# A change to a kernel

A Trainium2 kernel in raw Bass. Each change is traced through the code before it is run; then its result is given, and at the end why.

## The inputs

From the reference program:

~~~python
kernel_name = 'mk_gnn_resnorm_d2_gnn_r32_673f43'
_drawn_inputs = setup_inputs
def setup_inputs(seed: int=0):
    np.random.seed(seed)
    _w = jnp.asarray
    def _rec_inputs():
        import jax
        import jax.numpy as jnp
        _gk = jax.random.key(seed)
        x = 0.5001 + 0.2887 * jax.random.normal(jax.random.fold_in(_gk, 1), (3125, 128), jnp.float32)
        _s = jax.random.randint(jax.random.fold_in(_gk, 2), (50000,), 0, 3125, jnp.int32)
        _d = jax.random.randint(jax.random.fold_in(_gk, 3), (50000,), 0, 3125, jnp.int32)
        _loop = jnp.arange(3125, dtype=jnp.int32)
        src = jnp.concatenate([_s, _d, _loop])
        dst = jnp.concatenate([_d, _s, _loop])
        _o = jnp.argsort(dst, stable=True)
        src = src[_o]
        dst = dst[_o]
        edge_type_9 = jax.random.randint(jax.random.fold_in(_gk, 12), (103125,), 0, 9, jnp.int32)
        return (x, src, dst, edge_type_9)
    x, src, dst, edge_type_9 = _rec_inputs()
    def _L0_gnn_setup():
        import jax, jax.numpy as jnp
        import numpy as np
        N_NODES = 50000
        HIDDEN = 128
        N_REL = 9
        N_LAYERS = 3
        N_EDGES = 18750
        key = jax.random.key(seed)
        k1, k2, k3, k4, k5 = jax.random.split(key, 5)
        edge_index = jax.random.randint(k1, (2, N_EDGES), 0, N_NODES, dtype=jnp.int64 if jax.config.jax_enable_x64 else jnp.int32)
        edge_type = jax.random.randint(k2, (N_EDGES,), 0, N_REL, dtype=edge_index.dtype)
        embeddings = jax.random.uniform(k3, (N_NODES, HIDDEN), dtype=jnp.float32)
        weights = jax.random.uniform(k4, (N_LAYERS, N_REL, HIDDEN, HIDDEN), dtype=jnp.float32)
        biases = jax.random.uniform(k5, (N_LAYERS, N_REL, HIDDEN), dtype=jnp.float32)
        return {'edge_index': edge_index, 'edge_type': edge_type, 'embeddings': embeddings, 'weights': weights, 'biases': biases}
    _L0_gnn_all = _L0_gnn_setup()
    _L0_gnn_in = {k: v for k, v in _L0_gnn_all.items() if k in ('weights', 'biases')}
    del _L0_gnn_all
    def _L1_gnn_setup():
        import jax, jax.numpy as jnp
        import numpy as np
        N_NODES = 1250
        N_EDGES = 20000
        D_FEAT = 128
        key = jax.random.key(seed)
        k1, k2, k3, k4 = jax.random.split(key, 4)
        x = jax.random.normal(k1, (N_NODES, D_FEAT), dtype=jnp.float32)
        beta = jax.random.uniform(k2, (1,), dtype=jnp.float32)
        row = jax.random.randint(k3, (N_EDGES,), 0, N_NODES)
        col = (row + 1 + jax.random.randint(k4, (N_EDGES,), 0, N_NODES - 1)) % N_NODES
        edge_index = jnp.stack([row, col]).astype(jnp.int64)
        return {'x': x, 'beta': beta, 'edge_index': edge_index}
    _L1_gnn_all = _L1_gnn_setup()
    _L1_gnn_in = {k: v for k, v in _L1_gnn_all.items() if k in ('beta',)}
    del _L1_gnn_all
    return {'x': x, 'src': src, 'dst': dst, 'edge_type_9': edge_type_9, 'L0_gnn_weights': _L0_gnn_in['weights'], 'L0_gnn_biases': _L0_gnn_in['biases'], 'L1_gnn_beta': _L1_gnn_in['beta']}
def setup_inputs(seed=0):
    import zlib
    import numpy as np
    out = dict(_drawn_inputs(seed))
    spreads = {}
    factors = {}
    for name, (base, spread) in spreads.items():
        noise = np.random.default_rng([zlib.crc32(name.encode()), seed]).standard_normal(out[name].shape)
        drawn = base * np.exp(spread * noise) if base else spread * noise
        out[name] = jnp.asarray(drawn.astype(out[name].dtype))
    for name, factor in factors.items():
        out[name] = (out[name] * factor).astype(out[name].dtype)
    return out
~~~

## The kernel

This version passes the check below. Parts that the changes do not touch are left out, as marked.

~~~python
from contextlib import ExitStack
import concourse.bass as bass
from concourse import mybir
F32 = mybir.dt.float32
BF16 = mybir.dt.bfloat16
F16 = mybir.dt.float16
I32 = mybir.dt.int32
I16 = mybir.dt.int16
ALU = mybir.AluOpType
ACT = mybir.ActivationFunctionType
AX = mybir.AxisListType
P = 128
U = 8
HALF = 4
RB = 102
GR = 62
BODY = 24
PAIRS = 24
SLOTS = 4
BIG = 1.0e30
EPS = 1e-05
X0 = 6
KR = 28
KS = 14
ROW_BIT = 15
DIGIT = 11
def gnn_program(nc, x, src, dst, edge_type, weights, biases, beta, out):
    N, D = x.shape
    E = src.shape[0]
    L, R = weights.shape[0], weights.shape[1]
    NB = -(-N // P)
    NP = NB * P
    LAST = N - (NB - 1) * P
    RF = R * D
    ET = -(-E // (P * U)) * U
    FULL = E // ET
    REST = E - FULL * ET
    assert D == P and FULL == P - 1
    MB = -(-N // RB)
    NK = MB + 1
    PAD_ROW = MB * RB
    NT = -(-((E + MB * (P - 1)) // P) // BODY) * BODY
    TURNS = NT // BODY
    KW = NT + BODY
    GT = -(-E // P)
    LAP = MB - 1
    ROUNDS = GT // GR
    assert GT + LAP <= NT and ROUNDS * GR == GT and GR >= LAP + BODY and NT % PAIRS == 0 and PAIRS % SLOTS == 0
    SLOT_SHIFT = 16
    SLOT_MUL = -(-(1 << SLOT_SHIFT) // GR)
    assert GT * SLOT_MUL < 1 << 24 and all(t * SLOT_MUL >> SLOT_SHIFT == t // GR for t in range(GT))
    HN = -(-MB // SLOTS)
    TC = -(-NT // P)
    PW = P + 32
    SLO = [max(0, P * c - 32) for c in range(TC)]
    SHI = [min(GT, P * c + P) for c in range(TC)]
    assert LAP <= 32
    CP = 304
    EP = ET - CP
    HW = NT // 2
    ROW_SHIFT = 19
    ROW_MUL = -(-(1 << ROW_SHIFT) // RB)
    BLOCK_SHIFT = 10
    NINTH_SHIFT = 13
    NINTH_MUL = -(-(1 << NINTH_SHIFT) // R)
    JB = 5
    JOINT_MUL = -(-(1 << BLOCK_SHIFT) // JB)
    assert PAD_ROW * ROW_MUL < 1 << 24 and all(n * ROW_MUL >> ROW_SHIFT == n // RB for n in range(PAD_ROW + 1))
    assert all(n * NINTH_MUL >> NINTH_SHIFT == n // R for n in range(P % R * (R * NP // P) + P))
    assert all(b * JOINT_MUL >> BLOCK_SHIFT == b // JB for b in range(NB))
    assert CP <= REST and EP % KR == 0 and KR % KS == 0 and HW <= 512 and NT <= 1 << DIGIT
    assert BODY % PAIRS == 0 and BODY % U == 0 and U == 2 * SLOTS and ET <= KW and NT % SLOTS == 0
    assert R * NP < 1 << ROW_BIT and RB <= P and ROW_BIT + 7 <= 2 * DIGIT and NB % JB == 0 and PAD_ROW <= NP
    G3 = 3 * D
    XC = RF // G3
    XU = 5
    XB = 3
    XQ = NB * XC
    assert NB % XU == 0 and RF % G3 == 0
    XN = NB // XU
    BANKS = -(-NP // 512)
    assert BANKS == 7
    WIDTH = [min(512, NP - 512 * c) for c in range(BANKS)]
    CG = NB // JB
    CW = JB * RB
    assert CG <= 8 - XB and CW <= 512 and SLOTS * D <= 512
    CB = 10
    CR = 5
    CTURNS = -(-NT // CB)
    CQ = CTURNS * CB
    assert (L - 1) * TURNS < CTURNS < L * TURNS and CB % CR == 0 and CQ + CR < KW
    PARTS = [[] for _ in range(BODY)]
    for n in range(CG * CB):
        PARTS[n * BODY // (CG * CB)].append((n // CG, n % CG))
    BL = 3
    SC = BL * P
    CHUNKS = -(-NB // BL)
    SB = [min(BL, NB - BL * c) for c in range(CHUNKS)]
    SR = [min(P, MB * RB - P * (BL * c + n - 1)) for c, n in enumerate(SB)]
    SW = [P * (n - 1) + w for n, w in zip(SB, SR)]
    SK = CHUNKS * NB
    JL = 5
    SLICES = SK // JL
    VW = D + 1
    assert NB % JL == 0 and SC <= 512 and BL * VW <= 512 and SR[-1] >= LAST
    assert all(w == P for w in SR[:-1]) and SB[-1] == 1
    TO_TURN, TO_TOP, TO_SHIFT, LEAD = 2, 3, 5, NB + 7
    TO_PV, TO_OUT = LEAD + 2, LEAD + 4
    RING = 38
    assert RING >= TO_PV + 2
    table = nc.dram_tensor("scattered_edges", (P * NT, 1), I32, kind="Internal").ap()
    xt = nc.dram_tensor("x_of_type", (R * NP, D), F32, kind="Internal").ap()
    counts = nc.dram_tensor("edge_counts", (NB, P, NP), F32, kind="Internal").ap()
    absent = nc.dram_tensor("edge_absent", (NB, P, NP), BF16, kind="Internal").ap()
    with ExitStack() as ctx:
        def sb(name, shape, dt=F32):
            return ctx.enter_context(nc.sbuf_tensor(name, shape, dt))
        def sem(name):
            return ctx.enter_context(nc.semaphore(name))
# ... lines 120 to 128 left out
        iota_w = sb("iota_w", [P, RB])
        steps_down = sb("steps_down", [P, CG * P], F16)
        x0st = sb("x0st", [P, X0 - 2, 3 * D])
        arrays = sb("arrays", [P, 9, KW])
        gix, b7, tab = (arrays[:, n, :].bitcast(I32) for n in (0, 2, 3))
        rowf, wide, blk, key1, key2 = (arrays[:, n, :] for n in (1, 4, 5, 6, 7))
        blkt = arrays[:, 8, :].bitcast(I32)
        endcol = sb("endcol", [P, 1])
        ends = sb("ends", [P, MB], I32)
        betab = sb("betab", [P, 1])
        big = sb("big", [P, 1])
# ... lines 140 to 149 left out
        REGION = 26900
        region = sb("region", [P, REGION])
        used = [0]
        def part(words, dt=F32):
            a = region[:, used[0]:used[0] + words]
            used[0] += words
            assert used[0] <= REGION, used[0]
            return a if dt == F32 else a.bitcast(dt)
        eq = part(NK * ET // 2, BF16).rearrange("p (b t) -> p b t", b=NK)
        cum = part(NK * ET // 2, I16).rearrange("p (b t) -> p b t", b=NK)
        pay = part(CP * 2, I32).rearrange("p (t w) -> p t w", w=2)
        iota_s = part(NT // 2, F16)
        used[0] = MB * D
        cols = part(EP * 4)
        oh_q = part(KR * P, F16).rearrange("p (u d q) -> p u d q", u=KR, d=2)
        oh_s = part(KR * NT // 2, F16).rearrange("p (u s) -> p u s", u=KR)
        hot_q = part(KR * P // 2, F16).rearrange("p (u q) -> p u q", u=KR)
        pick = part(TC * PW).rearrange("p (c g) -> p c g", c=TC)
        wordt = part(TC * P)
        assert used[0] <= NK * ET
        keyb = blk[:, 0:ET // 2].bitcast(BF16)
        pos, posi, word = key1[:, 0:ET], blkt[:, 0:ET], key2[:, 0:ET].bitcast(I32)
        most = max(CP, EP)
        tmps = (blk[:, 0:most], wide[:, 0:most], rowf[:, 0:most], tab[:, 0:most].bitcast(F32))
        srci, dsti, typei = key1[:, 0:ET].bitcast(I32), key2[:, 0:ET].bitcast(I32), b7[:, 0:ET]
        used[0] = 0
        hn = part(MB * D)
        grow = part(GR * D)
        xst = part(XU * RF).rearrange("p (u w) -> p u w", u=XU)
        gpair = xst.rearrange("p u w -> p (u w)")[:, 0:NT].bitcast(I32)
        cl = part(CR * CG * P // 2, F16).rearrange("p (u w) -> p u w", u=CR)
        cr = part(CR * CW // 2, F16).rearrange("p (u w) -> p u w", u=CR)
        stage = part(NB * RB)
        mkst = part(NB * RB // 2, BF16)
        used[0] = 0
        unit = part(NP).rearrange("p (b d) -> p b d", b=NB)
        hA = part(NP)
        ring = part(RING * SC).rearrange("p (u w) -> p u w", u=RING)
        mk = part(3 * JL * SC // 2, BF16).rearrange("p (u j w) -> p u j w", u=3, j=JL)
        run = part(2 * SC).rearrange("p (u w) -> p u w", u=2)
        shift = part(2 * SC).rearrange("p (u w) -> p u w", u=2)
        spread = part(SC)
        ct = arrays[:, :, :].rearrange("p a w -> p (a w)")[:, 0:3 * JL * SC].rearrange("p (u j w) -> p u j w", u=3, j=JL)
        fin = wsb[:, :, :].rearrange("p r d -> p (r d)")[:, 0:NP].rearrange("p (b d) -> p b d", b=NB)
        ltri = oh[:, 0, :]
        shiftw = oh[:, 1, :]
        spots = x0st[:, :, :].rearrange("p u w -> p (u w)").bitcast(I32)
        slot_at, tile_due = spots[:, 0:NT], spots[:, NT:NT + NT // SLOTS]
        spare = oh[:, 2:8, :].rearrange("p u d -> p (u d)")
        x0 = [x0st[:, q, :] for q in range(X0 - 2)] + [spare[:, 0:G3], spare[:, G3:2 * G3]]
        iota_r = iota_w[:, 0:RB]
        ps = ctx.enter_context(nc.psum_tensor("ps", [P, 8, 512], F32))
        lane_r = ps[:, 5, 0:RB]
        lane_h = ps[:, 5, RB:RB + CG * P // 2].bitcast(F16)
        assert RB + CG * P // 2 <= 512
        s_edges = sem("s_edges")
        s_const = sem("s_const")
# ... lines 207 to 236 left out
        s_co = sem("s_co")
        s_ct = sem("s_ct")
        s_cz = sem("s_cz")
        s_cc = sem("s_cc")
        s_cm = sem("s_cm")
        s_cst = sem("s_cst")
        s_pl = sem("s_pl")
        s_un = sem("s_un")
# ... lines 245 to 263 left out
        block = ctx.enter_context(nc.Block())
        def values_of(eng, a, k, most, n, least=0):
            return nc.values_load_multi_w_load_instructions(
                a[0:1, bass.ds(k * n, n)], engines=[eng.engine], min_val=least, max_val=most)[1]
        def sums_at(k):
            return nc.values_load_multi_w_load_instructions(
                blkt[0:1, bass.ds(k * SLOTS, SLOTS)], engines=[mybir.EngineType.DVE], min_val=0, max_val=(MB - 1) * D,
                skip_runtime_bounds_check_because="blkt holds D times a group from 0 to MB - 1, made in this program")[1]
        def slots_at(k):
            return nc.values_load_multi_w_load_instructions(
                slot_at[0:1, bass.ds(k * PAIRS, PAIRS)], engines=[mybir.EngineType.PE], min_val=0, max_val=(GR - 1) * D,
                skip_runtime_bounds_check_because="slot_at holds D times a tile's number modulo GR, made in this program")[1]
        def reg_wait(eng, s, value):
            eng.wait_ge(s, value)
            eng.nop(nofuse=True)
        @block.vector
        def _(dve):
            steps = [0]
            def step(ins, mark=None):
                steps[0] += 1
                ins.then_inc(s_d, 1)
                dve.wait_ge(s_d, steps[0])
                if mark:
                    marks[mark] = steps[0]
# ... lines 288 to 343 left out
                def term(b):
                    nc_.scalar_tensor_tensor(out=tmps[b % 3][:, 0:n], in0=cum[:, b, lo:lo + n],
                                             scalar=off[:, b:b + 1], in1=eq[:, b, lo:lo + n],
                                             op0=ALU.add, op1=ALU.mult).then_inc(s_d, 1)
                    steps[0] += 1
# ... lines 349 to 390 left out
            def halves(n):
                return slice(n * HW, (n + 1) * HW)
            def plan(k):
# ... lines 394 to 423 left out
                else:
                    c = k - 13
                    w = min(P, NT - P * c)
                    nc_.tensor_scalar(pick[0:w, c, 0:SHI[c] - SLO[c]], iota_s[0:w, SLO[c]:SHI[c]], tilecol[0:w, c:c + 1],
                                      None, ALU.is_equal)
            MIDWAY = range(8, 8 + 2 * (13 + TC), 2)
            for t in range(EP):
                k = t % KR
                q, c = (cols[:, 4 * t + n:4 * t + n + 1] for n in range(2))
                if t >= KR and t % KS == 0:
                    dve.wait_ge(s_put, (t - KR) // KS + 1)
                nc_.tensor_scalar(hot_q[:, k, :], iota_s[:, 0:P], q, None, ALU.is_equal).then_inc(s_hot, 1)
                nc_.tensor_scalar(oh_s[:, k, :], iota_s, c, None, ALU.is_equal).then_inc(s_cell, 1)
                if t % 8 == 4 and t // 8 in MIDWAY:
                    plan(MIDWAY.index(t // 8))
            step(nc_.memset(hn[0:RB, :], 0.0))
# ... lines 440 to 449 left out
            def load_lanes(l):
                dve.wait_ge(s_ln, 1 + l)
            def one_hot(t):
                ins = nc_.tensor_scalar(oh[:, t % U, 0:RB], iota_r, rowf[:, t % NT:t % NT + 1], None, ALU.is_equal)
                if t % SLOTS == SLOTS - 1:
                    ins.then_inc(s_oh, 1)
            def cell_hots(q):
                nc_.tensor_scalar(cl[:, q % CR, :], lane_h, key1[:, q:q + 1], None, ALU.is_equal)
                nc_.tensor_scalar(cr[:, q % CR, :], lane_h[:, 0:CW], key2[:, q:q + 1], None, ALU.is_equal).then_inc(s_co, 1)
            dve.wait_ge(s_srt, 16)
            g, v, w = gpair[:, 0:NT], blk[:, 0:NT].bitcast(I32), tab[:, 0:NT]
# ... lines 461 to 471 left out
            step(nc_.tensor_scalar(g, g, (1 << ROW_BIT) - 1, None, ALU.bitwise_and))
            step(nc_.tensor_scalar(g, g, float(R * NP - 1), None, ALU.min))
            nc_.tensor_copy(rowf[:, NT:KW], rowf[:, 0:BODY])
            step(nc_.tensor_scalar(v, g, 7, None, ALU.arith_shift_right))
            step(nc_.tensor_scalar(w, g, P - 1, None, ALU.bitwise_and))
# ... lines 477 to 485 left out
            step(nc_.scalar_tensor_tensor(out=key2[:, 0:NT], in0=v, scalar=float(RB), in1=rowf[:, 0:NT],
                                          op0=ALU.mult, op1=ALU.add))
            step(nc_.tensor_scalar(wide[:, 0:NT], rowf[:, 0:NT], 0.0, 10000.0, ALU.min, ALU.mult))
            step(nc_.tensor_tensor(key2[:, 0:NT], key2[:, 0:NT], wide[:, 0:NT], ALU.add))
            step(nc_.tensor_scalar(wide[:, 0:NT], rowf[:, 0:NT], RB - 0.5, 10000.0, ALU.is_gt, ALU.mult))
            step(nc_.tensor_tensor(key2[:, 0:NT], key2[:, 0:NT], wide[:, 0:NT], ALU.add))
            nc_.memset(key2[:, NT:KW], -10000.0)
            nc_.memset(key1[:, NT:KW], 0.0)
            step(nc_.tensor_scalar(v, node, P - 1, None, ALU.bitwise_and))
            step(nc_.scalar_tensor_tensor(out=key1[:, 0:NT], in0=w, scalar=float(P), in1=v,
                                          op0=ALU.mult, op1=ALU.add))
            load_lanes(0)
            for q in range(CR - 1):
                cell_hots(q)
            def take_tiles(l, i, cells):
                first = NT * l
                for u in range(BODY):
                    n, t = divmod(u, SLOTS)
                    if t == 0:
                        bs = sums_at(i * (BODY // SLOTS) + n)
                        dve.wait_ge(s_used, (first + i * BODY + u) // SLOTS + 1)
                    one_hot(first + i * BODY + u + U)
                    for q, c in PARTS[u]:
                        if cells and c == 1:
                            dve.wait_ge(s_ct, i * CB + (CB * TURNS * l + q + 1))
                            cell_hots(i * CB + (CB * TURNS * l + q + CR - 1))
                    dve.wait_ge(s_add, i * BODY + (first + u + 2 * SLOTS))
                    h = hn[0:RB, bass.ds(bs[t], D)]
                    nc_.tensor_tensor(h, h, ps[0:RB, 6 + n % 2, t * D:(t + 1) * D], ALU.add).then_inc(s_add, 1)
            def take_turned(l, n, relu):
                lo, hi = SLOTS * n * RB, min(SLOTS * n + SLOTS, MB) * RB
                dve.wait_ge(s_tn, HN * (l - 1) + n + 1)
                if relu:
                    nc_.tensor_scalar(hB[:, lo:hi], ps[:, 5 + n % XB, 0:hi - lo], 0.0, None, ALU.max).then_inc(s_feat, 1)
                else:
                    nc_.tensor_copy(hB[:, lo:hi], ps[:, 5 + n % XB, 0:hi - lo]).then_inc(s_feat, 1)
            for l in range(L):
                if l:
                    for n in range(HN):
                        take_turned(l, n, True)
                    for q in range(XQ):
                        b, c, u = q // XC, q % XC, q // XC % XU
                        if c == 0 and XN * (l - 1) + b // XU:
                            dve.wait_ge(s_xd[u], 16 * (XN * (l - 1) + b // XU))
                        dve.wait_ge(s_xm, XQ * (l - 1) + q + 1)
                        nc_.tensor_tensor(xst[:, u, c * G3:(c + 1) * G3], ps[:, 5 + q % XB, 0:G3],
                                          bias[:, l * RF + c * G3:l * RF + (c + 1) * G3], ALU.add).then_inc(s_xe, 1)
                        if c == 1:
                            ins = nc_.memset(hn[0:RB, b * MB * D // NB:(b + 1) * MB * D // NB], 0.0)
                    step(ins)
                    load_lanes(l)
                full = min(TURNS, CTURNS - TURNS * l)
                for i in range(0, full):
                    take_tiles(l, i, True)
                if full < TURNS:
                    for i in range(full, TURNS):
                        take_tiles(l, i, False)
            for n in range(HN):
                take_turned(L, n, False)
            def moments(z, b):
                return nc_.bn_stats(stats[:, b, :], z[:, b, 0:D])
            def gather_moments():
                for b in range(NB):
                    ins = nc_.bn_aggr(mv[:, b, :], stats[:, b, :])
                step(ins)
            T0 = 3
            for b in range(0, NB, 4):
                n = min(4, NB - b)
                dve.wait_ge(s_t, T0 + b // 4 + 1)
                ins = nc_.tensor_tensor(nodes[:, b:b + n, 0:D], nodes[:, b:b + n, 0:D],
# ... lines 556 to 577 left out
            def keep_max(a):
                c, j = divmod(a, NB)
                w = SW[c]
                dve.wait_ge(s_ev, a + 1)
                best = run[:, c % 2, 0:w]
                if j == 0:
                    nc_.tensor_copy(best, ring[:, a % RING, 0:w]).then_inc(s_mx, 1)
                else:
                    dve.wait_ge(s_mx, a)
                    nc_.tensor_tensor(best, best, ring[:, a % RING, 0:w], ALU.max).then_inc(s_mx, 1)
            def find_top(c):
                n, w = SB[c], SR[c]
                wide_ = P if n > 1 else w
                dve.wait_ge(s_tr, c + 1)
                step(nc_.tensor_reduce(top[0:w, BL * c:BL * c + n],
                                       ps[0:w, 6, 0:n * P].rearrange("p (b m) -> p b m", b=n),
                                       AX.X, ALU.max, negate=True))
                nc_.tensor_tensor(spread[0:w, 0:n * wide_].rearrange("p (b m) -> p b m", b=n),
                                  ident[0:w, 0:wide_].unsqueeze(1).to_broadcast([w, n, wide_]),
                                  top[0:w, BL * c:BL * c + n].unsqueeze(2).to_broadcast([w, n, wide_]),
                                  ALU.mult).then_inc(s_dg, 1)
            def shifted(b):
                c, j = divmod(b, NB)
                if j == 0:
                    dve.wait_ge(s_sh, c + 1)
                s_ = ring[:, b % RING, 0:SW[c]]
                nc_.tensor_tensor(s_, s_, shift[:, c % 2, 0:SW[c]], ALU.add).then_inc(s_bs, 1)
            def weighted(b):
                c, j = divmod(b, NB)
                k = b // JL
                if b % JL == 0:
                    dve.wait_ge(s_cl[k % 3], 16 * (k // 3 + 1))
                dve.wait_ge(s_be, b + 1)
                e = ring[:, b % RING, 0:SW[c]]
                nc_.scalar_tensor_tensor(out=e, in0=e, scalar=1.0, in1=ct[:, k % 3, j % JL, 0:SW[c]],
                                         op0=ALU.min, op1=ALU.mult).then_inc(s_bw, 1)
            outs = [0]
            def sums_of(c):
                return ps[0:SR[c], 4 + c % 2, 0:SB[c] * VW].rearrange("p (t w) -> p t w", w=VW)
# ... lines 617 to 645 left out
            FULL_C = CHUNKS - 1
            for i in range(SK + LEAD + 1):
                if 1 <= i <= SK:
                    keep_max(i - 1)
                c = (i - NB - TO_TOP) // NB
                if (i - NB - TO_TOP) % NB == 0 and 0 <= c < CHUNKS:
                    find_top(c)
                if 0 <= i - LEAD < SK:
# ... lines 654 to 656 left out
                c, o = divmod(i - NB - TO_OUT, NB)
                if 0 <= c < FULL_C and o < (5 if c == FULL_C - 1 else 4):
                    finish(c, o)
            def normed(b, w=P):
                return nc_.tensor_scalar(fin[0:w, b, :], fin[0:w, b, :], mv[0:w, b, 0:1], mv[0:w, b, 1:2],
                                         ALU.subtract, ALU.mult)
            NF = BL * FULL_C
# ... lines 664 to 687 left out
        def _(sp):
# ... lines 689 to 709 left out
                sp.dma_start(xv[b * P:(b + 1) * P, 3 * c:3 * c + 3, :],
                             x0[q % X0].rearrange("p (r d) -> p r d", r=3)).then_inc(s_x0d[q % X0], 16)
            sp.wait_ge(s_d, marks["columns"])
            sp.wait_ge(s_scat, 16 * CP)
            sp.dma_start(tab[:, 0:NT], cells).then_inc(s_srt, 16)
            def pass_on(l):
                for t in range(GT):
                    sp.wait_ge(s_g[t % GR], 16 * (ROUNDS * l + t // GR + 1))
                    sp.sem_inc(s_seq, 1)
            pass_on(0)
            for l in range(1, L):
                for b in range(NB):
                    sp.wait_ge(s_xe, XB + XQ * (l - 1) + XC * (b + 1))
                    sp.dma_start(xv[b * P:(b + 1) * P, :, :],
                                 xst[:, b % XU, :].rearrange("p (r d) -> p r d", r=R)).then_inc(s_xd[b % XU], 16)
                pass_on(l)
            for u in range(XU):
                sp.wait_ge(s_xd[u], 16 * XN * (L - 1))
            sp.wait_ge(s_cst, 32 * CG * MB)
            def load_absent(k):
                if k >= 3:
                    sp.wait_ge(s_pa, JL * (k - 2))
                c, n = divmod(k, NB // JL)
                sp.dma_start(mk[:, k % 3, :, 0:SW[c]],
                             absent[JL * n:JL * n + JL, :, SC * c:SC * c + SW[c]].rearrange("j p m -> p j m"),
                             ).then_inc(s_mk[k % 3], 16)
            def load_counts(k):
                if k >= 3:
                    sp.wait_ge(s_bw, JL * (k - 2))
                c, n = divmod(k, NB // JL)
                sp.dma_start(ct[:, k % 3, :, 0:SW[c]],
                             counts[JL * n:JL * n + JL, :, SC * c:SC * c + SW[c]].rearrange("j p m -> p j m"),
                             ).then_inc(s_cl[k % 3], 16)
            for k in range(3):
                load_absent(k)
            sp.wait_ge(s_d, marks["added"])
            for k in range(3):
                load_counts(k)
            for k in range(3, 9):
                load_absent(k)
            for k in range(3, SLICES):
                if k + 6 < SLICES:
                    load_absent(k + 6)
                load_counts(k)
            for i in range(XN):
                sp.wait_ge(s_res, i + 1)
                lo, hi = i * XU, min((i + 1) * XU, NB - 1)
                sp.dma_start(out[lo * P:hi * P, :].rearrange("(b p) d -> p b d", p=P),
                             fin[:, lo:hi, :]).then_inc(s_out, 16)
# ... lines 759 to 761 left out
        def _(pool):
# ... lines 763 to 769 left out
            nc_.iota(iota_s, pattern=[[1, NT]], base=0, channel_multiplier=0,
                     allow_small_or_imprecise_dtypes=True).then_inc(s_pool, 1)
            nc_.iota(steps_down[:, :].rearrange("p (b m) -> p b m", m=P), pattern=[[P, CG], [0, P]], base=0, channel_multiplier=1,
                     allow_small_or_imprecise_dtypes=True).then_inc(s_pool, 1)
            nc_.iota(number[:, :], pattern=[[P, TC]], base=0, channel_multiplier=1,
# ... lines 775 to 792 left out
            for l in range(L):
# ... lines 794 to 799 left out
                for t in range(GT):
                    last = t + SLOTS - 1 - GR + LAP
                    if t % SLOTS == 0 and t + SLOTS - 1 >= GR:
                        pool.wait_ge(s_used, NT // SLOTS * l + last // SLOTS + 1)
                    pool.indirect_dma_start(
# ... lines 805 to 808 left out
        def _(pe):
            pe.wait_ge(s_pool, 13)
            pe.wait_ge(s_const, 112)
            def count_edges():
                pe.wait_ge(s_d, marks["counts"])
                pe.matmul(ps[:, 0, 0:NK], ltri, sm[:, 1, :], start=True, stop=True).then_inc(s_t, 1)
                pe.matmul(ps[:, 1, 0:NK], ones[:, :], sm[:, 1, :], start=True, stop=True).then_inc(s_t, 1)
            def turn_nodes(c):
                if c >= 2:
                    pe.wait_ge(s_x0c, c - 1)
                for b in range(4 * c, min(4 * c + 4, NB)):
                    mm = pe.transpose(ps[:, 2 + c % 2, (b % 4) * P:(b % 4 + 1) * P], nodes[:, b, 0:D], ident[:, :])
                mm.then_inc(s_x0t, 1)
            def first_x(b):
                pe.wait_ge(s_x0c, b // 4 + 1)
                for c in range(XC):
                    q = b * XC + c
                    if q >= 4:
                        pe.wait_ge(s_x0e, q - 3)
                    pe.matmul(ps[:, 4 + q % 4, 0:G3], ones[:, :], bias[:, c * G3:(c + 1) * G3],
                              start=True, stop=False)
                    pe.matmul(ps[:, 4 + q % 4, 0:G3], hB[:, b * P:(b + 1) * P],
                              wsb[:, 3 * c:3 * c + 3, :].rearrange("p r d -> p (r d)"),
                              start=False, stop=True).then_inc(s_x0m, 1)
            turn_nodes(0)
            for b in range(NB):
                if b % 4 == 0 and b // 4 + 1 < BANKS:
                    turn_nodes(b // 4 + 1)
                if b == 12:
# ... lines 838 to 842 left out
            for n in range(2):
                pe.matmul(ps[:, 5 + n, 0:HW], ones[0:MB - 1, :], past_t[0:MB - 1, n * HW:(n + 1) * HW],
                          start=True, stop=True)
            for n in range(2):
                pe.matmul(ps[:, 4 + 3 * n, 0:HW], shiftw[0:MB - 1, :], past_t[0:MB - 1, n * HW:(n + 1) * HW],
                          start=True, stop=True)
            for c in range(TC):
                w = min(P, NT - P * c)
                mm = pe.matmul(ps[0:w, 4, HW + c:HW + c + 1], past_t[0:MB - 1, P * c:P * c + w], shiftcol[0:MB - 1, 0:1],
                               start=True, stop=True)
            mm.then_inc(s_t, 1)
            def turn(source, ready=None):
                for b in range(NB):
                    if ready and b % 4 == 0:
                        ready(b // 4)
                    mm = pe.transpose(ps[:, b // 4, (b % 4) * P:(b % 4 + 1) * P], source(b), ident[:, :])
                    if b % 4 == 3 or b == NB - 1:
                        mm.then_inc(s_t, 1)
            pe.wait_ge(s_d, marks["totals"])
            for c in range(4):
                pe.matmul(ps[:, c, :], zerob[:, 0:P], zerob[:, :], start=True, stop=False,
                          skip_group_check=True)
            for t in range(EP):
# ... lines 866 to 868 left out
                for d in range(2):
                    for n in range(2):
                        mm = pe.matmul(ps[:, 2 * d + n, 0:HW], oh_q[:, k, d, :],
                                       oh_s[:, k, n * HW:(n + 1) * HW], start=False, stop=False,
                                       skip_group_check=True)
                if t % KS == KS - 1:
                    mm.then_inc(s_put, 1)
            for n in range(2):
                pe.matmul(ps[:, 4 + n, :], zerob[:, 0:P], zerob[:, :], start=True, stop=False, skip_group_check=True)
            pe.wait_ge(s_d, marks["words"])
            for c in range(TC):
                w = min(P, NT - P * c)
                mm = pe.transpose(ps[0:w, 6 + c // 4, c % 4 * P:(c % 4 + 1) * P], wide[:, P * c:P * c + w], ident[:, :])
                if c % 4 == 3 or c == TC - 1:
                    mm.then_inc(s_wt, 1)
            for c in range(TC):
                w = min(P, NT - P * c)
                if c % 4 == 0:
                    pe.wait_ge(s_wc, c // 4 + 1)
                for lo, hi in ((SLO[c], min(SHI[c], 512)), (max(SLO[c], 512), SHI[c])):
                    if lo < hi:
                        mm = pe.matmul(ps[:, 4 + lo // 512, lo % 512:lo % 512 + hi - lo], wordt[0:w, P * c:P * c + P],
                                       pick[0:w, c, lo - SLO[c]:hi - SLO[c]], start=False, stop=False,
                                       skip_group_check=True)
            mm.then_inc(s_pt, 1)
            pe.wait_ge(s_d, marks["rows"])
            for c in range(CG):
                pe.matmul(ps[:, c, 0:CW], zerob[:, 0:P], zerob[:, 0:CW], start=True, stop=False,
                          skip_group_check=True)
            pe.matmul(ps[:, 0, 0:RB], diag[:, P:2 * P], diag[:, P:P + RB], start=False, stop=False,
                      skip_group_check=True)
            def use_tiles(l, i, cells):
                first = NT * l
                for u in range(BODY):
                    n, t = divmod(u, SLOTS)
                    if u % PAIRS == 0:
                        at = slots_at((i * BODY + u) // PAIRS)
                        due = values_of(pe, tile_due, (i * BODY + u) // PAIRS, GT, PAIRS // SLOTS, 1)
                    if t == 0:
                        reg_wait(pe, s_seq, due[u % PAIRS // SLOTS] + GT * l)
                        pe.wait_ge(s_oh, i * (BODY // SLOTS) + (first // SLOTS + n + 1))
                        pe.wait_ge(s_add, i * BODY + (first + u + SLOTS))
                    mm = pe.matmul(ps[0:RB, 6 + n % 2, t * D:(t + 1) * D], oh[:, u % U, 0:RB], grow[:, bass.ds(at[u % PAIRS], D)],
                                   start=True, stop=True)
                    if t == SLOTS - 1:
                        mm.then_inc(s_used, 1)
                    for q, c in PARTS[u] if cells else ():
                        k = i * CB + (CB * TURNS * l + q)
                        if c == 0:
                            if q % CR == 0:
                                ready = values_of(pe, b7, k // CR, CG * (MB - 1) + 1, CR)
                            pe.wait_ge(s_co, k + 1)
                            reg_wait(pe, s_cz, ready[q % CR] + (CG - 1))
                        mm = pe.matmul(ps[:, c, 0:CW], cl[:, q % CR, c * P:(c + 1) * P], cr[:, q % CR, :],
                                       start=False, stop=False, skip_group_check=True)
                        if c == CG - 1:
                            mm.then_inc(s_ct, 1)
            def turn_steps():
                for b in range(CG):
                    mm = pe.transpose(ps[:, 5, RB + b * P // 2:RB + (b + 1) * P // 2].bitcast(BF16),
                                      steps_down[:, b * P:(b + 1) * P].bitcast(BF16), diag[:, P:2 * P])
                mm.then_inc(s_ln, 1)
            turn_steps()
            def turn_sums(l):
                pe.wait_ge(s_add, NT * l + 2 * SLOTS)
                for n in range(HN):
                    if n >= XB:
                        pe.wait_ge(s_feat, HN * (l - 1) + n - XB + 1)
                    for t in range(min(SLOTS, MB - SLOTS * n)):
                        b = SLOTS * n + t
                        mm = pe.transpose(ps[:, 5 + n % XB, t * RB:(t + 1) * RB], hn[0:RB, b * D:(b + 1) * D],
                                          ident[0:RB, 0:RB])
                    mm.then_inc(s_tn, 1)
                pe.wait_ge(s_feat, HN * l)
            for l in range(L):
                if l:
                    turn_sums(l)
                for q in range(XQ if l else 0):
                    b, c = q // XC, q % XC
                    pe.wait_ge(s_xe, XQ * (l - 1) + q + 1)
                    pe.matmul(ps[:, 5 + q % XB, 0:G3], hB[:, b * P:(b + 1) * P],
                              wsb[:, l * R + 3 * c:l * R + 3 * c + 3, :].rearrange("p r d -> p (r d)"),
                              start=True, stop=True).then_inc(s_xm, 1)
                if l:
                    pe.wait_ge(s_xe, XB + XQ * l)
                    turn_steps()
                full = min(TURNS, CTURNS - TURNS * l)
                for i in range(0, full):
                    use_tiles(l, i, True)
                if full < TURNS:
                    for i in range(full, TURNS):
                        use_tiles(l, i, False)
            pe.wait_ge(s_cz, CG + CG * MB)
            turn_sums(L)
            turn(lambda b: hB[:, b * P:(b + 1) * P])
            pe.wait_ge(s_d, marks["added"])
            turn(lambda b: unit[:, b, :], lambda c: pe.wait_ge(s_un, min(XN, (4 * c + 3) // XU + 1)))
            def scores(a):
                c, j = divmod(a, NB)
                k, w = a // JL, SW[c]
                if c == 0:
                    pe.wait_ge(s_bt, (P * j + P - 1) // 512 + 1)
                elif a == NB:
                    pe.wait_ge(s_bt, BANKS)
                if 1 <= a < 4:
                    pe.wait_ge(s_ut, a + 1)
                if a >= 4:
                    pe.wait_ge(s_ev, a - 3)
                pe.matmul(ps[:, a % 4, 0:w], hA[:, j * P:(j + 1) * P], hB[:, SC * c:SC * c + w], start=True, stop=False)
                if a % JL == 0:
                    pe.wait_ge(s_mk[k % 3], 16 * (k // 3 + 1))
                pe.matmul(ps[:, a % 4, 0:w], negi[:, :], mk[:, k % 3, j % JL, 0:w],
                          start=False, stop=True).then_inc(s_pa, 1)
            def turn_max(c):
                w = SR[c]
                pe.wait_ge(s_mx, NB * (c + 1))
                for t in range(SB[c]):
                    mm = pe.transpose(ps[0:w, 6, t * P:(t + 1) * P], run[:, c % 2, t * P:t * P + w], ident[:, :])
                mm.then_inc(s_tr, 1)
            def spread_max(c):
                pe.wait_ge(s_dg, c + 1)
                pe.matmul(ps[:, 7, 0:SW[c]], ones[0:SR[c], :], spread[0:SR[c], 0:SW[c]],
                          start=True, stop=True).then_inc(s_rp, 1)
            def weigh(b):
# ... lines 993 to 1000 left out
                for t in range(SB[c]):
                    mm = pe.matmul(ps[0:w, 4 + c % 2, t * VW:(t + 1) * VW], ring[:, b % RING, t * P:t * P + w],
                                   nodes[:, j, :], start=False, stop=(j == NB - 1), skip_group_check=True)
                mm.then_inc(s_bv, 1)
            for i in range(SK + TO_PV):
                if i < SK:
                    scores(i)
                c, o = divmod(i - NB, NB)
                if 0 <= c < CHUNKS and o == TO_TURN:
                    turn_max(c)
                if 0 <= c < CHUNKS and o == TO_SHIFT:
                    spread_max(c)
                if i >= TO_PV:
                    weigh(i - TO_PV)
        @block.scalar
        def _(act):
            def copy_turned(c):
                act.wait_ge(s_x0t, c + 1)
                n = min(4, NB - 4 * c)
                act.copy(hB[:, 4 * c * P:(4 * c + n) * P], ps[:, 2 + c % 2, 0:n * P]).then_inc(s_x0c, 1)
            copy_turned(0)
            for q in range(NB * XC):
                if q % (4 * XC) == 0 and q // (4 * XC) + 1 < BANKS:
                    copy_turned(q // (4 * XC) + 1)
                act.wait_ge(s_x0m, q + 1)
# ... lines 1026 to 1028 left out
            for t in range(EP):
                k = t % KR
                act.wait_ge(s_hot, t + 1)
                if t >= KR and t % KS == 0:
                    act.wait_ge(s_put, (t - KR) // KS + 1)
                for d in range(2):
# ... lines 1035 to 1037 left out
            for n in range(2):
                act.wait_ge(s_wt, n + 1)
                m = min(512, NT // P * P - 512 * n)
                ins = act.copy(wordt[:, 512 * n:512 * n + m], ps[:, 6 + n, 0:m])
                if 512 * n + m < NT and n:
                    ins = act.copy(wordt[0:NT % P, NT - NT % P:TC * P], ps[0:NT % P, 6 + n, m:m + P])
                ins.then_inc(s_wc, 1)
            act.wait_ge(s_d, marks["ends"])
            def refill(c, b):
                at = {b * RB // P: P + b * RB % P, b * RB // P + 1: b * RB % P}
                own = [j for j in range(c * JB, (c + 1) * JB) if j in at and (at[j] >= P or at[j] > P - RB)]
                runs = [(c * JB, (c + 1) * JB)]
                if own:
                    runs = [(lo, hi) for lo, hi in ((c * JB, own[0]), (own[-1] + 1, (c + 1) * JB)) if lo < hi]
                for lo, hi in runs:
                    ins = act.copy(ps[:, c, (lo - c * JB) * RB:(hi - c * JB) * RB], zerob[:, 0:(hi - lo) * RB])
                for j in own:
                    ins = act.copy(ps[:, c, (j - c * JB) * RB:(j - c * JB + 1) * RB], diag[:, at[j]:at[j] + RB])
                ins.then_inc(s_cz, 1)
            for b in range(MB):
                end = values_of(act, ends, b, CQ + 1, 1, 1)[0]
                reg_wait(act, s_ct, end)
                if b:
                    act.wait_ge(s_cst, 32 * CG * b)
                for c in range(CG):
                    act.copy(stage[:, CW * c:CW * (c + 1)], ps[:, c, 0:CW]).then_inc(s_cc, 1)
                    act.wait_ge(s_cc, CG * b + c + 1)
                    if b + 1 < MB:
                        refill(c, b + 1)
                    else:
                        act.sem_inc(s_cz, 1)
                act.activation(mkst, stage, ACT.Relu, bias=big[:, 0:1], scale=-BIG).then_inc(s_cm, 1)
                rows = slice(b * RB, (b + 1) * RB)
                act.wait_ge(s_cm, b + 1)
                for n, (a, t) in enumerate(((counts, stage), (absent, mkst))):
                    for c in range(CG):
                        if n or c:
                            act.wait_ge(s_cst, 16 * (2 * CG * b + CG * n + c))
                        act.dma_start(a[c * JB:(c + 1) * JB, :, rows].rearrange("j p m -> p j m"),
                                      t[:, CW * c:CW * (c + 1)].rearrange("p (j m) -> p j m", m=RB)).then_inc(s_cst, 16)
            act.wait_ge(s_d, marks["var0"])
            act.activation(sm[:, 9:11, 0:NB], sm[:, 9:11, 0:NB], ACT.Sqrt).then_inc(s_a, 1)
            act.wait_ge(s_d, marks["lengths"])
            for i in range(XN):
                act.wait_ge(s_pl, i + 1)
                for b in range(i * XU, (i + 1) * XU):
                    ins = act.activation(unit[:, b, :], nodes[:, b, 0:D], ACT.Copy, scale=sm[:, 10, b:b + 1])
                ins.then_inc(s_un, 1)
            for c in range(BANKS):
                act.wait_ge(s_t, 3 + 7 + c + 1)
                act.copy(hB[:, 512 * c:512 * c + WIDTH[c]], ps[:, c, 0:WIDTH[c]]).then_inc(s_ut, 1)
            for i in range(SK + LEAD):
                if i < SK:
                    c = i // NB
                    act.wait_ge(s_pa, i + 1)
                    if i >= RING:
                        act.wait_ge(s_bv, i - RING + 1)
                    act.copy(ring[:, i % RING, 0:SW[c]], ps[:, i % 4, 0:SW[c]]).then_inc(s_ev, 1)
                c, o = divmod(i - NB, NB)
                if 0 <= c < CHUNKS and o == TO_SHIFT:
                    act.wait_ge(s_rp, c + 1)
                    act.copy(shift[:, c % 2, 0:SW[c]], ps[:, 7, 0:SW[c]]).then_inc(s_sh, 1)
                if i >= LEAD:
                    b = i - LEAD
                    e = ring[:, b % RING, 0:SW[b // NB]]
                    act.wait_ge(s_bs, b + 1)
                    act.activation(e, e, ACT.Exp).then_inc(s_be, 1)
            NF = BL * (CHUNKS - 1)
# ... lines 1106 to 1109 left out
_INS = ['x', 'src', 'dst', 'edge_type_9', 'L0_gnn_weights', 'L0_gnn_biases', 'L1_gnn_beta']
def kernel(**inputs):
# ... lines 1112 to 1117 left out
    for name in _INS:
        a = _np.ascontiguousarray(inputs[name])
        arrays[f"in_{name}_dram"] = a
        args.append(nc.dram_tensor(f"in_{name}_dram", a.shape, _mybir.dt.from_np(a.dtype), kind="ExternalInput").ap())
    n, d = inputs['x'].shape
    args.append(nc.dram_tensor("out_0_dram", (n, d), _mybir.dt.float32, kind="ExternalOutput").ap())
# ... lines 1124 to 1127 left out
~~~

## The check

Each version is built for the chip and then run in the instruction-level simulator with its race detector on. The run must end, and the outputs must be finite and agree with the reference within bounds. A version can fail by a data race, a semaphore race, a deadlock, NaN or inf, wrong values, a read of memory that it has not written, or a refusal by the build. The simulator fills memory that was never written with NaN and refuses most reads of bytes that still belong to an earlier tile. The race detector takes semaphore waits and drains, with what follows from them, as order. Queue order serves between TensorE's matmuls and transposes, except in the row-tile case below; on another engine it does not order a compute instruction's write after an earlier compute instruction's read, whatever the distance. It also counts as data races, when nothing orders them, two engines on one PSUM bank and 32-partition quadrant, reads included; two matmuls from different row tiles of one tiling mode into one bank and quadrant; and two Pool instructions in which different Q7 cores both read or both write the same 16 partitions, the cores being counted from each operand's start partition. A wait on an engine's compute instruction covers its earlier compute instructions. Most reads of SBUF or PSUM bytes last written under another tensor's name are refused, padding included.

## Change 1, to the kernel above

~~~diff
--- before.py
+++ after.py
@@ -84,11 +84,12 @@
     CG = NB // JB
     CW = JB * RB
     assert CG <= 8 - XB and CW <= 512 and SLOTS * D <= 512
-    CB = 10
+    CB = 8
     CR = 5
+    CL = 8
     CTURNS = -(-NT // CB)
     CQ = CTURNS * CB
-    assert (L - 1) * TURNS < CTURNS < L * TURNS and CB % CR == 0 and CQ + CR < KW
+    assert (L - 1) * TURNS < CTURNS <= L * TURNS and CB % CL == 0 and CQ + CR < KW
     PARTS = [[] for _ in range(BODY)]
     for n in range(CG * CB):
         PARTS[n * BODY // (CG * CB)].append((n // CG, n % CG))
@@ -725,11 +726,12 @@
                 pass_on(l)
             for u in range(XU):
                 sp.wait_ge(s_xd[u], 16 * XN * (L - 1))
-            sp.wait_ge(s_cst, 32 * CG * MB)
             def load_absent(k):
                 if k >= 3:
                     sp.wait_ge(s_pa, JL * (k - 2))
                 c, n = divmod(k, NB // JL)
+                if n == 0:
+                    sp.wait_ge(s_cst, 32 * CG * min(MB, -(-(SC * c + SW[c]) // RB)))
                 sp.dma_start(mk[:, k % 3, :, 0:SW[c]],
                              absent[JL * n:JL * n + JL, :, SC * c:SC * c + SW[c]].rearrange("j p m -> p j m"),
                              ).then_inc(s_mk[k % 3], 16)
@@ -915,11 +917,11 @@
                     for q, c in PARTS[u] if cells else ():
                         k = i * CB + (CB * TURNS * l + q)
                         if c == 0:
-                            if q % CR == 0:
-                                ready = values_of(pe, b7, k // CR, CG * (MB - 1) + 1, CR)
+                            if q % CL == 0:
+                                ready = values_of(pe, b7, k // CL, CG * (MB - 1) + 1, CL)
                             pe.wait_ge(s_co, k + 1)
-                            reg_wait(pe, s_cz, ready[q % CR] + (CG - 1))
-                        mm = pe.matmul(ps[:, c, 0:CW], cl[:, q % CR, c * P:(c + 1) * P], cr[:, q % CR, :],
+                            reg_wait(pe, s_cz, ready[q % CL] + (CG - 1))
+                        mm = pe.matmul(ps[:, c, 0:CW], cl[:, k % CR, c * P:(c + 1) * P], cr[:, k % CR, :],
                                        start=False, stop=False, skip_group_check=True)
                         if c == CG - 1:
                             mm.then_inc(s_ct, 1)
@@ -958,8 +960,8 @@
                 if full < TURNS:
                     for i in range(full, TURNS):
                         use_tiles(l, i, False)
+            turn_sums(L)
             pe.wait_ge(s_cz, CG + CG * MB)
-            turn_sums(L)
             turn(lambda b: hB[:, b * P:(b + 1) * P])
             pe.wait_ge(s_d, marks["added"])
             turn(lambda b: unit[:, b, :], lambda c: pe.wait_ge(s_un, min(XN, (4 * c + 3) // XU + 1)))
~~~

### Trace

1. The diff, hunk by hunk.
 - Constants: `CB` 10→8, new `CL = 8`, and the assert is loosened to `CTURNS <= L * TURNS` and `CB % CL == 0`. This touches `CTURNS`, `CQ` and `PARTS`.
 - SP: `sp.wait_ge(s_cst, 32 * CG * MB)` is removed. `load_absent` gains a wait on `s_cst` at `n == 0` only. This touches `mk` (in `region`), DRAM `absent` and `counts`, and `s_cst`.
 - PE cells: `values_of` on `b7` now loads 8 values, and `cl`/`cr` are indexed by `k % CR`. This touches `s_cz`, `s_co` and PSUM banks 0 to 4.
 - PE tail: `turn_sums(L)` now precedes the wait on `s_cz`. This touches banks 5 to 7 and `hB`.

2. Constants. NB = 25, NP = 3200, MB = 31, ET = 808, GT = 806, GR = 62, NT = 840, TURNS = 35, KW = 864, CG = 5, CW = 510. Before, CTURNS = 84 and CQ = 840. Now CTURNS = 105 and CQ = 840. The asserts give 70 < 105 <= 105, 8 % 8 = 0 and 845 < 864, so all hold. CQ is unchanged, so the bound of `ends` and the final count of `s_ct` are the same. `full = min(35, 105 - 35 l)` is 35, 35, 35, so cells now run through the last turn of layer 2. Before, layer 2 had 14 turns with cells.

3. Cell slots. DVE writes slot `q % CR` for q = 8i + 280l + q' + 4, and PE reads `k % CR` with k = 8i + 280l + q'. For i = 1, q' = 0, k = 8 PE reads slot 3, and DVE filled cell 8 in slot 3. For the last cell, k = 839 gives slot 4 on both sides. Cell k+4 goes into the slot of k-1, and DVE first waits for `s_ct` at k+1, which covers cell k-1. The last fill is cell 843, inside `key2[:, NT:KW]`, which a memset wrote. The slots agree.

4. Does `ready` pick the right value? At q = 0, `k // CL` is i + 35l exactly and the load covers b7[8i+280l : +8]. For the last turn this is 832 to 839, inside NT. `ready[q % CL]` is then element q. PE holds 24 + 6 + 8 = 38 loaded values against 35 before. The Trainium skill does not state a register limit, so a small doubt remains.

5. Can the denser `PARTS` deadlock? Part n sits at u = n*24//40. Cell q's c = 1 is at floor(0.6(5q+1)) and c = 4 at floor(0.6(5q+4)), at most 2 tiles later. For q = 7 these are u = 21 and 23. DVE stalled at u has added every tile below u and has made one-hots up to u+7. PE at u' = u+2 needs `s_add` at u'+4 over a base of 8, meaning adds below u'-4, and these are done. The one-hot of its group of four is also made. No cycle arises.

6. The moved `turn_sums(L)`. It writes banks 5, 6 and 7 while ACT may still read banks 0 to 4, so no bank is shared. Could DVE still read `lane_h` in bank 5? The last `cell_hots` comes at u = 21, before the add of tile 21, and `turn_sums` waits for `s_add` at NT*l + 8, which covers every add and all earlier DVE work. The wait on `s_cz` still stands before `turn`, which writes banks 0 to 6. This hunk is clean.

7. The SP hunk, the DRAM side first. For c = 0, SW = 384 and ceil(384/102) = 4, so the wait is 32*5*4 = 640. ACT waits for each DMA's total before it issues the next, so 640 means that row groups 0 to 3 of both `counts` and `absent` have landed. The first load reads columns 0 to 383 and group 3 ends at column 408. For c = 7, ceil(3072/102) = 31, the full count. The DRAM reads are covered.

8. Now the SBUF side: who else holds the bytes of `mk`? The layout of `region` in words during the tiles:
 - `hn` 0-3968, `grow` to 11904, `xst` to 17664
 - `cl` (1600) to 19264, `cr` (1275) to 20539
 - `stage` (2550) 20539-23089, `mkst` (1275) 23089-24364

 The later layout:
 - `unit` 0-3200, `hA` to 6400
 - `ring` (38*384 = 14592) to 20992
 - `mk` (2880) 20992-23872, with 960 words per buffer

 So `mk[:, 0]` is 20992-21952 and lies wholly inside `stage`. `mk[:, 1]` (to 22912) does too. `mk[:, 2]` straddles `stage` and `mkst`.

9. The removed wait at 32*5*31 = 4960 was what kept the first `mk` loads behind ACT's last use of `stage` and `mkst`. Is there another order? SP arrives through `pass_on(2)`, which waits for the gather of t = 805. The pool's last wait, at t = 804, has last = 804 + 3 - 62 + 30 = 775 and asks `s_used` >= 420 + 193 + 1 = 614. That is tile 775 of layer 2, turn 32, roughly cell 560 + 258 = 818 of 840. Next come `s_xd` (the x stores) and `s_cst` >= 640, which was met long before, in the early row groups.

10. What is ACT doing then? Row group 30 is flushed only after `reg_wait(act, s_ct, end)` for its end, near the last cells, after PE's remaining turns. ACT then runs `act.copy(stage[:, CW * c:CW * (c + 1)], ps[:, c, 0:CW])`, `act.activation(mkst, stage, ...)` and ten `dma_start`s that read `stage` and `mkst`. SP's `load_absent(0)`, (1) and (2) write 20992-23872 with no wait on any of this. `load_absent(0..2)` all have k < 3, so not even `s_pa` holds them. ACT never waits on `s_mk` before writing `stage`. Neither direction is ordered.

11. Consequence. A DMA write into `mk[:, 0]` and ACT's write of `stage` columns 453 to 1412 meet unordered, as do that DMA and the stores of `stage` to `counts`. By the printed order SP comes free before the last group is flushed, so stale or overwritten counts and masks could also give wrong values. The race is present whatever the timing. The last `ring` words, 20539-20992, also lose their old order behind the `stage` stores, since `s_mk` no longer implies 4960 for the early slices.

12. Forecast. The cell renumbering, the 8-wide load and the moved `turn_sums(L)` hold up, apart from the small register doubt. The relaxed `s_cst` wait respects the DRAM rows but ignores that `mk` aliases `stage` and `mkst`. The first failure should be a data race in SBUF between SP's `absent` load and ACT's `stage`/`mkst` writes or their stores. Wrong values would only follow from it.

Verdict before the run: it fails with a data race (chance of passing: 4 in 100).

### Result

The version failed with a data race.

~~~text
RaceCondition: Single-core race (core 0)
WRITE(region) without proper synchronization with prior op READ(region) which is Activation instruction #1781, but this WRITE is only synchronized with Activation instructions through #1780. The current op is SDMA packets on HWDGE queue of SP (qSPDynamicHW) engines 0,1,2,3,4,5,6,7,8,9,10,11,12,13,14,15 (#143 on engine 0).
Prior Instruction I-101040 : ACT Activation out=[dt.bfloat16@region_set+46178:[[53800, 128], [1, 2550]]] in=[dt.float32@region_set+20539:[[26900, 128], [1, 2550]], dt.float32@big_set:[[1, 128], [1, 1]], -1000000000000000000000000000000, 0] func=ActivationFunctionType.Relu  update:S[s_cm]++1
Current Instruction I-35286 :  SP DMACopy wait:S[s_cst]>=640 out=[dt.bfloat16@region_set+41984:[[53800, 128], [384, 5], [1, 384]]] in=[dt.bfloat16@edge_absent_set:[[3200, 128], [409600, 5], [1, 384]]] queue=qSPDynamicHW mode=Copy oob_is_err=True cce_op=AluOpType.bypass single_packet=False ant_dge_precooked=True  update:S[s_mk0]+=16
~~~

## Trying a fix

Steps 8 to 10 already found this fault. Prior #1781 reads `stage` from 20539 in `activation(mkst, stage, ...)`. SP's mask load writes bf16 offset 41984, word 20992, after only `s_cst` >= 640. `mk` needs bytes free by then; `run` also needs the final `mkst` store ordered.

~~~diff
--- before.py
+++ after.py
@@ -184,8 +184,8 @@
         mkst = part(NB * RB // 2, BF16)
         used[0] = 0
+        ring = part(RING * SC).rearrange("p (u w) -> p u w", u=RING)
+        mk = part(3 * JL * SC // 2, BF16).rearrange("p (u j w) -> p u j w", u=3, j=JL)
         unit = part(NP).rearrange("p (b d) -> p b d", b=NB)
         hA = part(NP)
-        ring = part(RING * SC).rearrange("p (u w) -> p u w", u=RING)
-        mk = part(3 * JL * SC // 2, BF16).rearrange("p (u j w) -> p u j w", u=3, j=JL)
         run = part(2 * SC).rearrange("p (u w) -> p u w", u=2)
         shift = part(2 * SC).rearrange("p (u w) -> p u w", u=2)
@@ -963,4 +963,5 @@
             turn_sums(L)
             pe.wait_ge(s_cz, CG + CG * MB)
+            pe.wait_ge(s_cst, 32 * CG * MB)
             turn(lambda b: hB[:, b * P:(b + 1) * P])
             pe.wait_ge(s_d, marks["added"])
~~~

`mk` moves to words 14592 to 17472, inside `xst`, whose stores SP has awaited through `s_xd`. The total stays 25792. `unit`, `hA` and `run` now overlap the count staging, so PE waits for `s_cst` 4960 before `turn`; ACT's stores do not depend on that turn, so no cycle arises. The early mask loads remain. The risk is a left-out line that writes `unit` or `hA` before that turn, or the unmeasured register need. Chance of passing: 80 in 100.

The patched version passed the check.

The pass confirms the SBUF fault and its cure: `mk` now lies in 14592 to 17472, over `xst` bytes whose stores SP awaits. The patched version was not run on a chip. Against the forecast's "now overlap", `run` already lay over `mkst` from 23872. The wait for 4960 stands before `turn`, earlier than the printed writes of `unit` and `run` need, and gives up PE's overlap with the last stores. The lines that write `hA`, which now lies over `stage` and `mkst`, are left out, so that they come after this wait rests on the pass and not on printed code. No hunk was tested alone.

## Why change 1 failed

A completion wait on a DRAM tensor can also be the only order between the SBUF buffers of the two sides. Before the change, `sp.wait_ge(s_cst, 32 * CG * MB)` protected `stage` and `mkst` until the last store had landed. The rule comes from the message; that unsynchronised concurrent access to the same memory is a real hazard is stated by the Trainium skill's architecture page. A chip could store mask bytes as counts (not run).

The trace in hindsight. The forecast of an SBUF data race on the first `absent` load was right, and steps 8 to 10 decided it. Steps 11 and 12 name ACT's writes of `stage`/`mkst` or their stores as the other party, but the message names the Relu's read of `stage`. Step 11 is false where "The last `ring` words, 20539-20992, also lose their old order behind the `stage` stores": ACT itself waits for 16 * (300 + 5) = 4880 before the last group's first `absent` store, which covers every `stage` store, and ACT fills `ring` later. What did lose its order there is `run`, from word 23872, behind the final `mkst` store, which ACT did not await. Step 5 says "one-hots up to u+7"; `one_hot` for u+8 precedes the cell wait. It also makes PE reach the end of cell 7 ("u = 21 and 23"), while by step 3's count of `s_ct` the wait asks only for cell 6, whose c = 4 sits at u = 20; the printed lines do not show where `s_ct` starts, and step 5 finds no cycle on either count. Step 10 follows group 30; the message names no group. The patched version keeps the 8-wide load and the moved `turn_sums(L)` and passed, so the register doubt of step 4 did not come true. Step 6 stands.

To carry over. When a completion wait on a DRAM tensor is relaxed, also list which SBUF bytes that wait kept apart: here the load's destination reused the staging buffer of the stores. The DRAM rows and the SBUF bytes must both be ordered; one wait may serve both, but a wait that covers the rows alone does not.
